# A change to a kernel

A Trainium2 kernel in raw Bass. Each change is traced through the code before it is run; then its result is given, and at the end why.

## The inputs

The reference program's inputs, by name, type and shape:

~~~text
x: float32 [12500, 32]
src: int32 [200000]
dst: int32 [200000]
edge_attr3_2x32: float32 [200000, 2, 32]
edge_attr_4: float32 [200000, 4]
edge_attr_8: float32 [200000, 8]
L0_gnn_W1: float32 [32, 32]
L0_gnn_b1: float32 [32]
L0_gnn_W2s: float32 [32, 64]
L0_gnn_b2s: float32 [64]
L0_gnn_W2d: float32 [32, 64]
L0_gnn_b2d: float32 [64]
L0_gnn_attn: float32 [1, 2, 32]
L2_gnn_W1: float32 [8, 64]
L2_gnn_b1: float32 [64]
L2_gnn_W2: float32 [64, 64]
L2_gnn_b2: float32 [64]
L2_gnn_W3: float32 [64, 256]
L2_gnn_b3: float32 [256]
L2_gnn_Ws: float32 [8, 8]
L2_gnn_Wv: float32 [8, 8]
L3_gnn_w: float32 [4, 32, 32]
L3_gnn_fc_w: float32 [1, 64]
L3_gnn_fc_b: float32 [1]
L3_gnn_bias: float32 [32]
~~~

## The kernel

This version passes the check below. Parts that the changes do not touch are left out, as marked.

~~~python
import concourse.bass as bass
from concourse import mybir
from contextlib import ExitStack
F32 = mybir.dt.float32
I32 = mybir.dt.int32
BF16 = mybir.dt.bfloat16
ALU = mybir.AluOpType
ACT = mybir.ActivationFunctionType
AX = mybir.AxisListType
NODES, REAL_EDGES, FEAT = 12500, 200000, 32
EP = 128
EDGES = EP * 1568
COLS = EDGES // EP
CH = 16
PAIRS = COLS // (2 * CH)
NP = 128
NB = -(-NODES // NP)
TAIL = NODES - (NB - 1) * NP
NPAD = NB * NP
GR = 4
# ... lines 21 to 25 left out
ATT_ROW = ATT_SUMS + HEADS3
class Chain:
    def __init__(self, eng, sem):
        self.eng, self.sem, self.n = eng, sem, 0
    def link(self, ins):
        self.n += 1
        return ins.then_inc(self.sem, 1)
# ... lines 33 to 35 left out
    def until(self, n):
        self.eng.wait_ge(self.sem, n)
    def join(self):
        self.eng.wait_ge(self.sem, self.n)
    def step(self, ins):
        self.link(ins)
        self.join()
    def restart(self):
        if self.n:
            self.join()
            self.eng.sem_clear(self.sem)
            self.n = 0
class Kernel:
    def __init__(self, nc, stack):
        self.nc, self.stack, self.sems, self.used, self.owned = nc, stack, {}, [], 0
    def sem(self, name):
        if name not in self.sems:
            self.sems[name] = self.stack.enter_context(self.nc.semaphore(name))
        if name not in self.used:
            self.used.append(name)
        return self.sems[name]
    def own(self, name):
        self.owned += 1
        return self.stack.enter_context(self.nc.semaphore(f"{name}_{self.owned}"))
# ... lines 60 to 66 left out
    def wait(self, eng, who, sem, value):
        if isinstance(value, int):
            if value > 0:
                eng.wait_ge(sem, value)
            return
        eng.wait_ge(sem, value)
        eng.sem_inc(self.sem("tick_" + who), 1)
def pairs(eng, body, first=0, end=PAIRS, ahead=False):
    if first == 0:
        body(0)
        first = 1
# ... lines 78 to 89 left out
def build(nc, A, out):
    top = ExitStack()
    with top:
        K = Kernel(nc, top)
# ... lines 94 to 97 left out
        def sb(stack, name, shape, dt=F32):
            return stack.enter_context(nc.sbuf_tensor(once(name), shape, dt))
        def ps(stack, name, shape, dt=F32):
            return stack.enter_context(nc.psum_tensor(once(name), shape, dt))
# ... lines 102 to 107 left out
        ones = sb(top, "ones", [128, 128])
        before = sb(top, "before", [128, 128])
        iota_row = sb(top, "iota_row", [128, 128], BF16)
        pbase = sb(top, "pbase", [128, 1])
        node_of = sb(top, "node_of", [NP, NB])
        zbias = sb(top, "zbias", [NP, 128])
# ... lines 114 to 129 left out
        ev_rows = dram("ev_rows", (EDGES + NPAD, 64))
# ... lines 131 to 142 left out
        with ExitStack() as st:
# ... lines 144 to 146 left out
            loaded, made, iotas = K.sem("loaded"), K.sem("made"), K.sem("iotas")
            chain_v, chain_p = K.sem("chain_v"), K.sem("chain_p")
            zeroed = K.sem("zeroed")
            block = st.enter_context(nc.Block())
            @block.sync
            def _(sp):
                sp.dma_start(src_i[:, :], edge_rows(A["src"])).then_inc(loaded, 16)
                sp.dma_start(dst_i[:, :], edge_rows(A["dst"])).then_inc(loaded, 16)
                full = (NB - 1) * NP
                sp.dma_start(x[:, 0:NB - 1, :], A["x"][0:full, :].rearrange("(b l) f -> l b f", l=NP)).then_inc(loaded, 16)
                sp.wait_ge(zeroed, 1)
                sp.dma_start(x[0:TAIL, NB - 1, :], A["x"][full:NODES, :]).then_inc(loaded, 16)
                sp.wait_ge(loaded, 64)
            @block.gpsimd
            def _(pool):
# ... lines 162 to 166 left out
                c.step(nc.gpsimd.memset(before[:, :], 0.0))
                nc.gpsimd.affine_select(out=ident[:, :], in_=ident[:, :], compare_op=ALU.not_equal, fill=1.0,
                                        base=0, pattern=[[-1, 128]], channel_multiplier=1).then_inc(made, 1)
                nc.gpsimd.affine_select(out=before[:, :], in_=before[:, :], compare_op=ALU.is_ge, fill=1.0,
# ... lines 171 to 173 left out
            def _(dve):
                nc.vector.memset(zeros[:, :], 0.0)
                nc.vector.memset(x[:, NB - 1, :], 0.0).then_inc(zeroed, 1)
                nc.vector.memset(zbias[:, :], 0.0)
                nc.vector.memset(ones[:, :], 1.0)
                dve.wait_ge(iotas, 3)
                nc.vector.tensor_copy(node_of[:, :], node_i[:, :])
                nc.vector.tensor_copy(iota_row[:, :], iota_i[:, :])
                nc.vector.tensor_copy(pbase[:, :], pbase_i[:, :])
                dve.wait_ge(made, 2)
                nc.vector.tensor_copy(identb[:, :], ident[:, :])
        K.recycle()
        class EdgeMasks:
            def __init__(self, name, first_keys, last_keys):
                self.first_keys, self.last_keys = first_keys, last_keys
                self.cont = sb(top, "cont_" + name, [EP, COLS])
# ... lines 190 to 196 stand in the diff
                self.nxt_i = sb(st, "nxt_i", [EP, 1], I32)
                self.nxt = sb(st, "nxt", [EP, 1])
                self.prv_i = sb(st, "prv_i", [EP, 1], I32)
                self.prv = sb(st, "prv", [EP, 1])
# ... lines 201 to 207 stand in the diff
                sp.dma_start(self.nxt_i[0:EP - 1, :], self.first_keys[1:EP, :], allow_slow_non_contiguous=True).then_inc(self.edge_in, 16)
                sp.dma_start(self.prv_i[1:EP, :], self.last_keys[0:EP - 1, :], allow_slow_non_contiguous=True).then_inc(self.edge_in, 16)
            def turn(self, pe):
                pe.wait_ge(self.diags, 2)
                for k in range(2):
                    nc.tensor.matmul(self.rows[:, k, 0:EP], ones[0:EP, :], self.diag[:, k, :], start=True, stop=True).then_inc(self.rowed, 1)
            def make(self, dve, c, key_i):
                cont, key, first_seg, length, rows, ends = self.cont, self.key, self.first_seg, self.length, self.rows, self.ends
# ... lines 216 to 221 left out
                if ends:
                    c.link(nc.vector.memset(ends.last_seg[:, COLS - 1:COLS], 1.0))
                    c.link(nc.vector.tensor_tensor_scan(ends.last_seg[:, 0:COLS - 1][:, ::-1], cont[:, 1:COLS][:, ::-1], cont[:, 1:COLS][:, ::-1],
# ... lines 225 to 237 left out
                c.step(nc.vector.tensor_copy(self.fwd_row[:, :], rows[:, 0, 0:EP]))
                c.step(nc.vector.tensor_tensor(self.fwd_all[:, :], self.fwd_row[:, :], rows[:, 1, 0:EP], ALU.mult))
                if ends:
                    c.link(nc.vector.memset(ends.bwd_row[:, 0:1], 0.0))
                    c.step(nc.vector.tensor_copy(ends.bwd_row[:, 1:EP], rows[:, 0, 0:EP - 1]))
                    c.step(nc.vector.tensor_tensor(ends.bwd_all[:, :], ends.bwd_row[:, :], rows[:, 1, 0:EP], ALU.mult))
        class SegmentEnds:
            def __init__(self, st):
                self.first_seg = sb(st, "first_seg", [EP, COLS])
                self.last_seg = sb(st, "last_seg", [EP, COLS])
                self.bwd_row = sb(st, "bwd_row", [128, EP])
                self.bwd_all = sb(st, "bwd_all", [128, EP])
        by_dst = EdgeMasks("dst", edge_rows(A["dst"])[:, 0:1], edge_rows(A["dst"])[:, COLS - 1:COLS])
# ... lines 251 to 256 left out
        def node_stage(begin, finish, n_out=FEAT, operand=None, weights=None, gather=None, normal=None, then=None, stores=None):
# ... lines 258 to 260 left out
            with ExitStack() as st:
# ... lines 262 to 277 left out
                spread_in, zeroed, begun, varied, rooted, renewed, done, stored, chain_v = (K.sem(n) for n in (
                    "spread_in", "zeroed", "begun", "varied", "rooted", "renewed", "done", "stored0", "chain_v"))
                n_turned, n_copied, n_prod, n_taken = ([K.sem(f"{n}{k}") for k in range(2)] for n in ("n_turned", "n_copied", "n_prod", "n_taken"))
# ... lines 281 to 301 left out
                def _(pool):
                    if gather:
                        table, rows, target = gather
                        for g in range(SETS):
                            for b in range(g * SET, (g + 1) * SET):
                                pool.indirect_dma_start(target[:, b, :], None, table,
                                                        bass.IndirectOffsetOnAxis(ap=rows[:, b:b + 1], axis=0)).then_inc(sums_in[g], 16)
# ... lines 309 to 311 left out
                def _(pe):
                    if products and not wide:
                        pe.wait_ge(spread_in, 64 * len(products))
                    for g, at in enumerate(sets):
                        for n, (source, w, outs) in enumerate(products):
# ... lines 317 to 319 left out
                            for q, (b, m) in enumerate(pieces):
                                piece = source[:, at.start + b, :] if wide else source[:, at.start + b:at.start + b + m, :].rearrange("p b f -> p (b f)")
                                last = nc.tensor.transpose(turned_ps[n][0:128 if wide else m * FEAT, q, :], piece, ident[:, :])
                            last.then_inc(n_turned[n], 1)
# ... lines 324 to 326 left out
                            for q, (b, m) in enumerate(pieces):
                                k = 128 if wide else m * FEAT
                                last = nc.tensor.matmul(prod[n][:, b * outs:(b + m) * outs], turned[n][0:k, q, :],
                                                        w if wide else spread_w[n][0:k, 0:m * outs], start=True, stop=True)
                            last.then_inc(n_prod[n], 1)
# ... lines 332 to 355 left out
                def _(dve):
                    c = Chain(dve, chain_v)
                    if products and not wide:
# ... lines 359 to 361 left out
                        dve.sem_inc(zeroed, 1)
# ... lines 363 to 372 left out
                    def before_product(g):
# ... lines 374 to 379 left out
                        dve.sem_inc(begun, 1)
# ... lines 381 to 384 left out
                    for g, at in enumerate(sets):
                        if g + 1 < SETS:
                            before_product(g + 1)
                        if weights is not None:
                            finish(c, at, product_of(0, g, n_out))
                            c.join()
                            dve.sem_inc(n_taken[0], 1)
                        if normal == "after":
                            normalize(g, at)
                        if then:
                            dve.sem_inc(renewed, 1)
                            then[2](c, at, product_of(1, g, then[1]))
                            c.join()
                            dve.sem_inc(n_taken[1], 1)
                        dve.sem_inc(done, 1)
                    c.restart()
            K.recycle()
        def mend_sums(table, width):
            final = edge_rows(table)[:, COLS - 1, :]
            with ExitStack() as st:
# ... lines 405 to 407 left out
                ends = sb(st, "ends", [EP, width])
# ... lines 409 to 411 left out
                loaded, turned, scanned, backed, mended, chain_v = (K.sem(n) for n in (
# ... lines 413 to 416 left out
                def _(sp):
                    sp.dma_start(tails[:, :], final).then_inc(loaded, 16)
                @block.tensor
                def _(pe):
                    pe.wait_ge(loaded, 16)
                    nc.tensor.transpose(turn[:, :], tails[:, :], ident[0:EP, 0:EP]).then_inc(turned, 1)
                    pe.wait_ge(scanned, 1)
                    nc.tensor.transpose(back[:, :], carry_t[:, 0:EP], ident[0:width, 0:width]).then_inc(backed, 1)
                @block.vector
                def _(dve):
# ... lines 427 to 434 left out
                    nc.vector.tensor_tensor(fixed[:, :], back[:, :], ends[:, :], ALU.add).then_inc(mended, 1)
                    c.restart()
                @block.gpsimd
                def _(pool):
                    pool.indirect_dma_start(ends[:, :], None, table, bass.IndirectOffsetOnAxis(ap=by_dst.endrow[:, 0:1], axis=0)).then_inc(got, 16)
                    pool.wait_ge(mended, 1)
                    pool.wait_ge(loaded, 16)
                    pool.indirect_dma_start(table, bass.IndirectOffsetOnAxis(ap=by_dst.endrow[:, 0:1], axis=0), fixed[:, :], None).then_inc(put_back, 16)
                    pool.wait_ge(put_back, 16)
            K.recycle()
        class SegmentSums:
            def __init__(self, st, width, table, beside=None, psum=0):
                self.width, self.table, self.beside = width, edge_rows(table), beside
                if psum:
                    held = [ps(st, f"fresh{k}", [EP, -(-width * (CH + 1) // 512) * 512]) for k in range(psum)]
                    whole = [f[:, 0:width * (CH + 1)].rearrange("p (f c) -> p f c", c=CH + 1) for f in held]
                    self.fresh = [whole[k % psum] for k in range(2)]
                else:
                    self.fresh = [sb(st, f"fresh{k}", [EP, width, CH + 1]) for k in range(2)]
                self.keep = [sb(st, f"keep{k}", [EP, width, CH + 1]) for k in range(2)]
                self.run = [sb(st, f"run{k}", [EP, width, CH + 1]) for k in range(2)]
                self.rows = [sb(st, f"rows{k}", [EP, CH, table.shape[1]]) for k in range(2)]
                self.kept, self.scanned, self.copied = K.sem("kept"), K.sem("scanned"), K.sem("copied")
                self.stored = [K.sem(f"stored{k}") for k in range(2)]
            def message(self, k):
                return self.fresh[k][:, :, 1:CH + 1]
            def start(self):
                for k in range(2):
                    last = nc.vector.memset(self.keep[k][:, :, 0], 0.0)
                return [last, nc.vector.memset(self.run[1][:, :, CH], 0.0)]
            def mask(self, act, t, k):
                K.wait(act, "act", self.scanned, t - 1)
                flags = by_dst.cont[:, cols(t)].unsqueeze(1).to_broadcast([EP, self.width, CH])
                nc.scalar.copy(self.keep[k][:, :, 1:CH + 1], flags).then_inc(self.kept, 1)
            def carry(self, c, k):
                return c.mark(nc.vector.tensor_copy(self.fresh[k][:, :, 0], self.run[1 - k][:, :, CH]))
            def scan(self, dve, c, t, k, carried=False, settle=True):
# ... lines 472 to 476 left out
                K.wait(dve, "dve", self.copied, t - 1)
                flat = lambda ap: ap[:, :, :].rearrange("p f c -> p (f c)")
                nc.vector.tensor_tensor_scan(flat(self.run[k]), flat(self.keep[k]), flat(self.fresh[k]), 0.0,
# ... lines 480 to 482 left out
            def store(self, act, t, k, i):
                K.wait(act, "act", self.scanned, t + 1)
                K.wait(act, "act", self.stored[k], i * 16)
                if self.beside:
                    nc.scalar.copy(self.rows[k][:, :, self.width:], self.beside[k])
                nc.scalar.copy(self.rows[k][:, :, 0:self.width], self.run[k][:, :, 1:CH + 1].rearrange("p f c -> p c f")).then_inc(self.copied, 1)
                K.wait(act, "act", self.copied, t + 1)
                act.dma_start(self.table[:, cols(t), :], self.rows[k][:, :, :]).then_inc(self.stored[k], 16)
            def finish(self, act):
# ... lines 492 to 504 stand in the diff
            def rows(self, k):
                return self.run[k][:, :, 1:CH + 1].rearrange("p f c -> p c f")
            def place(self, pool, nodes, first_rows, table_of_nodes, first_key, scattered):
                for b in range(NB):
                    pool.indirect_dma_start(self.whole, bass.IndirectOffsetOnAxis(ap=first_rows[:, b:b + 1], axis=0),
                                            nodes(b), None).then_inc(scattered, 16)
                pool.indirect_dma_start(self.init[:, :], None, table_of_nodes,
                                        bass.IndirectOffsetOnAxis(ap=first_key, axis=0)).then_inc(scattered, 16)
            PLACED = 16 * (NB + 1)
# ... lines 514 to 520 stand in the diff
                K.wait(act, "act", self.spread, t - 1)
# ... lines 522 to 535 stand in the diff
                neg_first = sb(st, "neg_first", [EP, COLS])
                neg_last = sb(st, "neg_last", [EP, COLS])
                same = sb(st, "same", [EP, COLS + 1])
                run = sb(st, "run", [EP, n_heads, COLS])
                tot = sb(st, "tot", [EP, n_heads, COLS])
                edge_t = sb(st, "edge_t", [n_heads, 2, EP])
                flags_t = sb(st, "flags_t", [n_heads, 4, EP])
                carry_t = sb(st, "carry_t", [n_heads, 2, EP + 1])
                carry = sb(st, "carry", [EP, 2, n_heads])
                turn = ps(st, "turn", [n_heads, 2, 512])
                back = ps(st, "back", [EP, 2, 512])
                tot_done, turned, scanned, backed, shifted, exped, chain_v = (K.sem(n) for n in (
                    "tot_done", "turned", "scanned", "backed", "shifted", "exped", "chain_v"))
# ... lines 549 to 563 left out
                def _(dve):
                    c = Chain(dve, chain_v)
                    def totals(r, flags, op0, op1):
                        for j in range(n_heads):
                            c.link(nc.vector.tensor_tensor_scan(run[:, j, :], flags[:, 0:COLS], e[:, j, :], -BIG if op1 == ALU.max else 0.0, op0, op1))
                        c.join()
                        for j in range(n_heads):
                            c.link(nc.vector.tensor_tensor_scan(tot[:, j, ::-1], flags[:, 1:COLS + 1][:, ::-1], run[:, j, ::-1], -BIG if op1 == ALU.max else 0.0, op0, ALU.max))
                        c.join()
                        dve.sem_inc(tot_done, 1)
# ... lines 574 to 582 left out
                        dve.sem_inc(scanned, 1)
# ... lines 584 to 610 left out
        def load(pairs_):
            loaded = K.sem("loaded")
            with nc.Block() as block:
                @block.sync
                def _(sp):
                    for target, source in pairs_:
                        sp.dma_start(target, source, allow_slow_non_contiguous=True).then_inc(loaded, 16)
                    sp.wait_ge(loaded, 16 * len(pairs_))
            K.recycle()
        def on_all(ap, n=NP):
            return ap.unsqueeze(0).to_broadcast([n, ap.shape[0]])
        ends_stack = ExitStack()
        dst_ends = SegmentEnds(ends_stack)
        e0 = ExitStack()
        alpha = sb(e0, "alpha", [EP, HEADS0, COLS])
        lo_s = sb(e0, "lo_s", [EP, COLS], BF16)
        hi_s = sb(e0, "hi_s", [EP, COLS], BF16)
        fd_stack = ExitStack()
        f_d = sb(fd_stack, "f_d", [NP, NB, 64])
        with ExitStack() as st:
# ... lines 631 to 635 left out
            def project(c, at, product):
                for half, f in enumerate((f_s, f_d)):
                    side = slice(64 * half, 64 * half + 64)
                    c.link(nc.vector.tensor_tensor(f[:, at, :], product[:, :, side], bias[:, side].unsqueeze(1).to_broadcast([NP, SET, 64]), ALU.add))
            node_stage(lambda c, at: None, project, 128, h, w[:, :], normal="before",
                       stores=lambda at: [(node_rows(tab_s0)[:, at, :], f_s[:, at, :]), (node_rows(tab_d0)[:, at, :], f_d[:, at, :])])
        FILL = 6272
        PIECES = COLS * 64 // FILL + COLS * HEADS3 // FILL
        EARLY = 12
        with ExitStack() as st:
            lo_d = sb(st, "lo_d", [EP, COLS], BF16)
            hi_d = sb(st, "hi_d", [EP, COLS], BF16)
            bits = sb(st, "bits", [EP, COLS], I32)
            attn = sb(st, "attn", [EP, 64])
# ... lines 650 to 674 stand in the diff
            def _(sp):
                sp.dma_start(attn[:, :], on_all(A["L0_gnn_attn"].rearrange("a h f -> (a h f)"), EP)).then_inc(loaded, 16)
                for k in range(2):
                    sp.dma_start(idx[k][:, :], src_rows[:, cols(k)]).then_inc(idx_in[k], 16)
                by_dst.load(sp)
                def body(i):
                    for k in range(2):
# ... lines 682 to 690 left out
            def _(pool):
# ... lines 692 to 699 left out
                pool.wait_ge(cleared, 16 * PIECES)
                pool.wait_ge(starts, 1)
                ev.place(pool, lambda b: f_d[:, b, :], first_dst, tab_d0, dst_i[:, 0:1], placed)
                pairs(pool, body, first=EARLY)
            @block.scalar
            def _(act):
                zeroed_pieces = 0
                def bring(t, k, i):
                    K.wait(act, "act", scored, t - 1)
                    K.wait(act, "act", stored[k], i * 16 + 16)
                    act.dma_start(en_back[k][:, :, :], edge_rows(en_rows)[:, cols(t), :]).then_inc(back_in[k], 16)
                    ev.load(act, t, k)
                for k in range(2):
                    act.wait_ge(idx_in[k], 16)
                for table, width in ((ev_rows, 64), (own_rows, HEADS3)):
                    filled = edge_rows(table[0:EDGES, :]).rearrange("p c f -> p (c f)")
                    for n in range(COLS * width // FILL):
                        act.dma_start(filled[:, n * FILL:(n + 1) * FILL].rearrange("p (n r) -> p n r", r=zeros.shape[1]),
                                      zeros[:, :].unsqueeze(1).to_broadcast([EP, FILL // zeros.shape[1], zeros.shape[1]])).then_inc(cleared, 16)
                        zeroed_pieces += 1
                        act.wait_ge(cleared, 16 * zeroed_pieces)
                act.wait_ge(placed, ev.PLACED)
                bring(0, 0, 0)
                bring(1, 1, 0)
                ev.lay(act, 0, 0, 0)
# ... lines 725 to 730 stand in the diff
                            bring(t + 2, k, i + 1)
                pairs(act, body, ahead=True)
            @block.tensor
# ... lines 734 to 756 stand in the diff
                    c.step(nc.vector.tensor_scalar(bits[:, :], key[:, :], 7, None, ALU.arith_shift_right))
                    c.step(nc.vector.tensor_copy(hi[:, :], bits[:, :]))
# ... lines 759 to 777 stand in the diff
                    if base is not None:
                        c.link(nc.vector.tensor_copy(base[:, :], start_of[:, :]))
                    c.step(nc.vector.tensor_scalar(has[:, :], counts[:, :], 0.0, None, ALU.is_gt))
                    c.step(nc.vector.scalar_tensor_tensor(start_of[:, :], start_of[:, :], -float(EDGES), has[:, :], ALU.add, ALU.mult))
                    c.step(nc.vector.tensor_scalar(start_of[:, :], start_of[:, :], float(EDGES), None, ALU.add))
                    c.step(nc.vector.tensor_scalar(end_f[:, :], has[:, :], -1.0, 1.0, ALU.mult, ALU.add))
                    c.step(nc.vector.tensor_tensor(end_f[:, :], end_f[:, :], node_of[:, :], ALU.mult))
                    c.step(nc.vector.tensor_tensor(start_of[:, :], start_of[:, :], end_f[:, :], ALU.add))
                    c.step(nc.vector.tensor_copy(first[:, :], start_of[:, :]))
                    dve.sem_inc(starts, 1)
                    c.restart()
                def count_dst(i):
                    for k in range(2):
                        t = 2 * i + k
                        K.wait(dve, "dve", counted, t - 1)
                        hot(lo_d, hi_d, t, k)
                pairs(dve, count_dst)
                prefix(0, first_dst, last_dst, has_dst, None)
                dve.wait_ge(placed, ev.PLACED)
# ... lines 797 to 811 stand in the diff
                        K.wait(dve, "dve", scored, t + 1)
                        c.restart()
                pairs(dve, body)
                prefix(1, first_src, last_src, has_src, base_src)
        fd_stack.close()
        K.recycle()
        segment_softmax(alpha, HEADS0, 1e-9)
        with ExitStack() as st:
# ... lines 820 to 825 left out
            hot_lo = [sb(st, f"hot_lo{k}", [EP, CH, 128], BF16) for k in range(2)]
            hot_hi = [sb(st, f"hot_hi{k}", [EP, CH, NB], BF16) for k in range(2)]
# ... lines 828 to 836 left out
            ends = [sb(st, f"ends{k}", [EP, CH, 2], I32) for k in range(2)]
            place_ps = ps(st, "place_ps", [NP, NB])
            turn_ps = [ps(st, f"turn_ps{k}", [NP, GR, 128], BF16) for k in range(2)]
            own_ps = ps(st, "own_ps", [EP, GR, EP])
            cross_ps = ps(st, "cross_ps", [EP, 2, 512])
            rank_ps = [ps(st, f"rank_ps{k}", [EP, GR, NB]) for k in range(2)]
            S = SegmentSums(st, FEAT, sums)
            rows_in = [K.sem(f"rows_in{k}") for k in range(2)]
            sent = [K.own(f"sent{k}") for k in range(2)]
            (shifted, exped, multiplied, hots, turned, turned_sb, samed, copied_same, ranked, selected, placed, place_out, posed,
             chain_v, triangle) = (K.sem(n) for n in (
                 "shifted", "exped", "multiplied", "hots", "turned", "turned_sb", "samed", "copied_same", "ranked",
                 "selected", "placed", "place_out", "posed", "chain_v", "triangle"))
# ... lines 850 to 863 left out
            def _(pool):
                def body(i):
                    for k in range(2):
                        t = 2 * i + k
                        K.wait(pool, "pool", posed, t + 1)
                        for g in range(CH):
                            pool.indirect_dma_start(by_src, bass.IndirectOffsetOnAxis(ap=pos_i[k][:, g:g + 1], axis=0),
                                                    ends[k][:, g, :], None).then_inc(sent[k], 16)
# ... lines 872 to 875 left out
            def _(pe):
                def turn(n, k, q):
                    K.wait(pe, "pe", turned_sb, n - 1)
                    for g in range(GR):
                        last = nc.tensor.transpose(turn_ps[q % 2][:, g, 0:EP], hot_lo[k][:, q * GR + g, :], identb[0:EP, 0:EP])
                    last.then_inc(turned, 1)
                def rank(n, k, q):
# ... lines 883 to 885 left out
                    for b in range(GR):
# ... lines 887 to 891 left out
                        last = nc.tensor.matmul(o, own_same[s][:, b, :], hot_hi[k][:, q * GR + b, :], start=False, stop=True)
                    last.then_inc(ranked, 1)
                def body(i):
                    for k in range(2):
                        for q in range(GROUPS):
# ... lines 897 to 900 left out
                            elif not known_ge(t, last_chunk):
                                K.wait(pe, "pe", hots, t + 2)
# ... lines 903 to 909 left out
                            for a in range(GR - 1):
                                bank, at = cross(a, a + 1)
                                later = hot_tb[q][:, a + 1:GR, :].rearrange("p c e -> p (c e)")
                                last = nc.tensor.matmul(cross_ps[:, bank, at:at + (GR - 1 - a) * EP], hot_tb[q][:, a, :], later, start=True, stop=True)
                            last.then_inc(samed, 1)
                            K.wait(pe, "pe", place_out, n + 1)
                            nc.tensor.matmul(place_ps[:, :], ident[:, :], place_sb[q][:, :], start=True, stop=False)
                            for g in range(GR):
                                last = nc.tensor.matmul(place_ps[:, :], hot_lo[k][:, q * GR + g, :], hot_hi[k][:, q * GR + g, :],
                                                        start=False, stop=g == GR - 1)
                            last.then_inc(placed, 1)
# ... lines 921 to 925 left out
                K.wait(pe, "pe", hots, 1)
# ... lines 927 to 967 left out
            def _(dve):
# ... lines 969 to 978 left out
                def hot(t, k):
                    K.wait(dve, "dve", ranked, (t - 1) * GROUPS)
                    nc.vector.tensor_tensor(hot_lo[k][:, :, :], iota_row[0:EP, :].unsqueeze(1).to_broadcast([EP, CH, 128]),
                                            lo_s[:, cols(t)].unsqueeze(2).to_broadcast([EP, CH, 128]), ALU.is_equal)
                    nc.vector.tensor_tensor(hot_hi[k][:, :, :], iota_row[0:EP, 0:NB].unsqueeze(1).to_broadcast([EP, CH, NB]),
                                            hi_s[:, cols(t)].unsqueeze(2).to_broadcast([EP, CH, NB]), ALU.is_equal).then_inc(hots, 1)
# ... lines 985 to 1000 left out
                def send(t, k, i):
# ... lines 1002 to 1006 left out
                    dve.sem_inc(posed, 1)
                def body(i):
                    for k in range(2):
# ... lines 1010 to 1023 left out
                        if not first_chunk(t):
                            summed = add_exps(t - 1, 1 - k)
# ... lines 1026 to 1070 left out
        def gather_rows(st):
            idx = [sb(st, f"idx{k}", [EP, CH], I32) for k in range(2)]
            rows = [sb(st, f"hs{k}", [EP, CH, FEAT]) for k in range(2)]
            idx_in = [K.sem(f"idx_in{k}") for k in range(2)]
# ... lines 1075 to 1098 left out
        with ExitStack() as st:
            rows, gathered, load_idx, gather = gather_rows(st)
# ... lines 1101 to 1109 left out
            key_in, b3_in, weights_in, parts_in, blank, split = (K.sem(n) for n in ("key_in", "b3_in", "weights_in", "parts_in", "blank", "split"))
            laid, chain_v = K.sem("laid"), K.sem("chain_v")
# ... lines 1112 to 1125 left out
            def _(sp):
# ... lines 1127 to 1130 left out
                sp.dma_start(b3[:, :], A["L2_gnn_b3"].unsqueeze(0)).then_inc(b3_in, 16)
# ... lines 1132 to 1156 left out
            def _(act):
                def body(i):
                    for k in range(2):
# ... lines 1160 to 1162 left out
                        nc.scalar.copy(S.message(k), rows[k][:, :, :].rearrange("p c f -> p f c")).then_inc(laid, 1)
# ... lines 1164 to 1167 left out
            def _(dve):
# ... lines 1169 to 1181 left out
                dve.sem_inc(split, 1)
# ... lines 1183 to 1204 left out
        with ExitStack() as st:
            rows, gathered, load_idx, gather = gather_rows(st)
# ... lines 1207 to 1224 left out
            radial_in = [K.sem(f"radial_in{k}") for k in range(2)]
            (turned, turned_sb, hid1, act1, hid2, act2, tpw, taken, chain_v, chain_odd, used, scaled, widened, prepared, sh_in) = (
                K.sem(n) for n in ("turned", "turned_sb", "hid1", "act1", "hid2", "act2", "tpw", "taken", "chain_v", "chain_odd", "used",
# ... lines 1228 to 1249 left out
            def _(pe):
# ... lines 1251 to 1254 left out
                def hidden1(t):
                    K.wait(pe, "pe", turned_sb, t + 1)
                    K.wait(pe, "pe", act2, 2 * t)
                    for a in range(2):
                        for b in range(4):
                            last = nc.tensor.matmul(hid_ps[:, a, b * EP:(b + 1) * EP], w1[:, a * 4 + b, :], radial_t[:, :], start=True, stop=True)
                        last.then_inc(hid1, 1)
# ... lines 1262 to 1264 left out
                def products(t, k, q):
# ... lines 1266 to 1269 left out
                    for j in range(2):
# ... lines 1271 to 1273 left out
                        last = nc.tensor.matmul(o, ones_b[:, :], b3_rows[:, :, :].rearrange("p o n -> p (o n)"), start=False, stop=True)
                    last.then_inc(tpw, 1)
# ... lines 1276 to 1294 left out
            def _(act):
# ... lines 1296 to 1309 left out
                def widen(t, k, i):
# ... lines 1311 to 1316 left out
                    nc.scalar.copy(zv_wide[k][:, :, :, :, :].rearrange("p c i u w -> p (c i u) w"),
                                   zv[k][:, :, :, :].rearrange("p c i u -> p (c i u)").unsqueeze(2).to_broadcast([EP, CH * 3 * MUL, MUL])).then_inc(widened, 1)
# ... lines 1319 to 1339 left out
            def _(dve):
# ... lines 1341 to 1346 left out
                def prepare(c, t, k, i):
# ... lines 1348 to 1352 left out
                    nc.vector.tensor_tensor(zv[k][:, :, :, :], hv.rearrange("p c u i -> p c i u"),
                                            sh0.unsqueeze(3).to_broadcast([EP, CH, 3, MUL]), ALU.mult).then_inc(scaled, 1)
                    c.link(nc.vector.tensor_tensor(zz[k][:, :, 0, :], hs, sh0.to_broadcast([EP, CH, MUL]), ALU.mult))
                    return c.mark(nc.vector.tensor_tensor(hv1[:, :, :, :], hv, sh1(t), ALU.mult))
                def dot(c, t, k, multiplied):
                    c.until(multiplied)
                    K.wait(dve, "dve", scaled, t + 1)
                    dve.sem_inc(prepared, 1)
# ... lines 1361 to 1363 left out
                def body(i):
                    for k in range(2):
# ... lines 1366 to 1379 left out
                        for q in range(4):
# ... lines 1381 to 1399 left out
                            if q:
                                total(q - 1, done)
                                summed = c.n
# ... lines 1403 to 1415 left out
                        dve.sem_inc(used, 1)
# ... lines 1417 to 1438 left out
        def mend_attention():
            wide = FEAT + 1
            heads = [wide, HEADS3, EP]
            with ExitStack() as st:
                tails = sb(st, "tails", [EP, ATT_ROW])
                ends = sb(st, "ends", [EP, ATT_ROW])
                fixed = sb(st, "fixed", [EP, ATT_ROW])
                both = sb(st, "both", [EP, 2, HEADS3, wide])
# ... lines 1447 to 1458 left out
                loaded, arranged, turned, shifted, exped, scanned, backed, mended, chain_v = (K.sem(n) for n in (
# ... lines 1460 to 1463 left out
                def _(sp):
                    sp.dma_start(tails[:, :], edge_rows(sums3)[:, COLS - 1, :]).then_inc(loaded, 16)
                @block.tensor
                def _(pe):
                    pe.wait_ge(arranged, 1)
                    for n in range(2):
                        for j in range(HEADS3):
                            last = nc.tensor.transpose(turn[:, n, j, 0:EP], both[:, n, j, :], ident[0:EP, 0:EP])
                    last.then_inc(turned, 1)
                    pe.wait_ge(scanned, 1)
                    for n, row in enumerate((carry, carry_top)):
                        for j in range(HEADS3):
                            last = nc.tensor.transpose(back[:, n, j * 64:j * 64 + wide], row[:, j, 0:EP], ident[0:wide, 0:wide])
                    last.then_inc(backed, 1)
# ... lines 1478 to 1484 left out
                def _(dve):
# ... lines 1486 to 1493 left out
                    dve.wait_ge(loaded, 16)
# ... lines 1495 to 1497 left out
                    dve.sem_inc(arranged, 1)
# ... lines 1499 to 1506 left out
                    dve.sem_inc(shifted, 1)
# ... lines 1508 to 1512 left out
                    dve.sem_inc(scanned, 1)
# ... lines 1514 to 1522 left out
                    dve.sem_inc(shifted, 1)
# ... lines 1524 to 1532 left out
                    dve.sem_inc(mended, 1)
                    c.restart()
                @block.gpsimd
                def _(pool):
                    pool.indirect_dma_start(ends[:, :], None, sums3, bass.IndirectOffsetOnAxis(ap=by_src_masks.endrow[:, 0:1], axis=0)).then_inc(got, 16)
                    pool.wait_ge(mended, 1)
                    pool.wait_ge(loaded, 16)
# ... lines 1540 to 1542 left out
        with ExitStack() as st:
            idx = [sb(st, f"idx{k}", [EP, CH, 2], I32) for k in range(2)]
            rows = [sb(st, f"hs{k}", [EP, CH, FEAT + HEADS3]) for k in range(2)]
# ... lines 1546 to 1555 left out
            idx_in = [K.sem(f"idx_in{k}") for k in range(2)]
            gathered = [K.own(f"gathered{k}") for k in range(2)]
            masked, shifted, exped, scored, used, turned, started, chain_v = (
                K.sem(n) for n in ("masked", "shifted", "exped", "scored", "used", "turned", "started", "chain_v"))
# ... lines 1560 to 1570 left out
            def _(pool):
                own.place(pool, lambda b: a_src[:, b, :], first_src, tab_a3, first_key[:, 0:1], placed)
                def body(i):
                    for k in range(2):
                        t = 2 * i + k
                        K.wait(pool, "pool", idx_in[k], i * 16 + 16)
                        K.wait(pool, "pool", scored, t - 1)
# ... lines 1578 to 1583 left out
            def _(act):
# ... lines 1585 to 1589 left out
                def body(i):
                    for k in range(2):
                        t = 2 * i + k
                        K.wait(act, "act", shifted, t - 1)
                        nc.scalar.copy(no_cont_h[k][:, :, 1:CH + 1],
                                       no_cont[:, cols(t)].unsqueeze(1).to_broadcast([EP, HEADS3, CH])).then_inc(masked, 1)
# ... lines 1596 to 1604 left out
                        nc.scalar.copy(turned_rows[k][:, :, :], rows[k][:, :, 0:FEAT].rearrange("p c f -> p f c")).then_inc(turned, 1)
# ... lines 1606 to 1612 left out
                        nc.scalar.copy(S.keep[k][:, 0:ATT, 1:CH + 1].rearrange("p (h f) c -> p h f c", h=HEADS3),
                                       rescale.unsqueeze(2).to_broadcast([EP, HEADS3, FEAT, CH])).then_inc(S.kept, 1)
# ... lines 1615 to 1618 left out
            def _(dve):
# ... lines 1620 to 1630 left out
                dve.sem_inc(started, 1)
                c.restart()
                def body(i):
                    for k in range(2):
# ... lines 1635 to 1641 left out
                        dve.sem_inc(scored, 1)
                        c.step(nc.vector.scalar_tensor_tensor(score[:, :, 1:CH + 1], score_in[:, :, :], 0.2, score_in[:, :, :], ALU.mult, ALU.max))
                        K.wait(dve, "dve", masked, t + 1)
                        K.wait(dve, "dve", S.copied, t - 1)
# ... lines 1646 to 1650 left out
                        dve.sem_inc(shifted, 1)
# ... lines 1652 to 1657 left out
                        dve.sem_inc(used, 1)
# ... lines 1659 to 1705 left out
~~~

## The check

Each version is built for the chip and then run in the instruction-level simulator with its race detector on. The run must end, and the outputs must be finite and agree with the reference within bounds. A version can fail by a data race, a semaphore race, a deadlock, NaN or inf, wrong values, a read of memory that it has not written, or a refusal by the build. The simulator fills memory that was never written with NaN and refuses most reads of bytes that still belong to an earlier tile.

## Change 1, to the kernel above

~~~diff
--- before.py
+++ after.py
@@ -190,7 +190,7 @@
                 self.endrow = sb(top, "endrow_" + name, [EP, 1], I32)
                 self.fwd_row = sb(top, "fwd_row_" + name, [128, EP])
                 self.fwd_all = sb(top, "fwd_all_" + name, [128, EP])
-            def scratch(self, st, ends=None):
+            def scratch(self, st, ends=None, rows=None):
                 self.ends = ends
                 self.first_seg = ends.first_seg if ends else sb(st, "first_seg", [EP, COLS])
                 self.key = sb(st, "key", [EP, COLS])
@@ -201,7 +201,7 @@
                 self.goes_on = sb(st, "goes_on", [EP, 4])
                 self.length = sb(st, "length", [EP, 1])
                 self.diag = sb(st, "diag", [EP, 2, EP])
-                self.rows = ps(st, "rows", [128, 2, 512])
+                self.rows = ps(st, "rows", [128, 2, 512]) if rows is None else rows
                 self.edge_in, self.filled, self.diags, self.rowed = (K.sem(n) for n in ("edge_in", "edge_filled", "edge_diags", "edge_rowed"))
             def load(self, sp):
                 sp.wait_ge(self.filled, 1)
@@ -492,13 +492,19 @@
                 for k in range(2):
                     act.wait_ge(self.stored[k], 16 * PAIRS)
         class Spread:
-            def __init__(self, st, width, table, masks):
-                self.masks = masks
+            def __init__(self, st, width, table, masks, psum=False):
+                self.masks, self.psum = masks, psum
                 self.width, self.whole, self.table = width, table, edge_rows(table[0:EDGES, :])
                 self.raw = [sb(st, f"raw{k}", [EP, CH, width]) for k in range(2)]
-                self.fresh = [sb(st, f"sfresh{k}", [EP, width, CH + 1]) for k in range(2)]
                 self.keep = [sb(st, f"skeep{k}", [EP, width, CH + 1]) for k in range(2)]
-                self.run = [sb(st, f"srun{k}", [EP, width, CH + 1]) for k in range(2)]
+                if psum:
+                    held = ps(st, "sheld", [EP, -(-width * (CH + 1) // 512) * 512])
+                    whole = held[:, 0:width * (CH + 1)].rearrange("p (f c) -> p f c", c=CH + 1)
+                    self.fresh = self.run = [whole, whole]
+                    self.freed = K.sem("spread_freed")
+                else:
+                    self.fresh = [sb(st, f"sfresh{k}", [EP, width, CH + 1]) for k in range(2)]
+                    self.run = [sb(st, f"srun{k}", [EP, width, CH + 1]) for k in range(2)]
                 self.init = sb(st, "sinit", [EP, width])
                 self.raw_in = [K.sem(f"raw_in{k}") for k in range(2)]
                 self.laid, self.spread = K.sem("spread_laid"), K.sem("spread_done")
@@ -514,7 +520,8 @@
             def start(self):
                 for k in range(2):
                     last = nc.vector.memset(self.keep[k][:, :, 0], 0.0)
-                return [last, nc.vector.tensor_copy(self.run[1][:, :, CH], self.init[:, :])]
+                first = self.fresh[0][:, :, 0] if self.psum else self.run[1][:, :, CH]
+                return [last, nc.vector.tensor_copy(first, self.init[:, :])]
             def load(self, eng, t, k):
                 eng.dma_start(self.raw[k][:, :, :], self.table[:, cols(t), :]).then_inc(self.raw_in[k], 16)
             def lay(self, act, t, k, i):
@@ -522,14 +529,19 @@
                 flags = self.masks.cont[:, cols(t)].unsqueeze(1).to_broadcast([EP, self.width, CH])
                 nc.scalar.copy(self.keep[k][:, :, 1:CH + 1], flags)
                 K.wait(act, "act", self.raw_in[k], i * 16 + 16)
+                if self.psum:
+                    K.wait(act, "act", self.freed, t + 1)
                 nc.scalar.copy(self.fresh[k][:, :, 1:CH + 1], self.raw[k][:, :, :].rearrange("p c f -> p f c")).then_inc(self.laid, 1)
             def scan(self, dve, c, t, k):
-                c.step(nc.vector.tensor_copy(self.fresh[k][:, :, 0], self.run[1 - k][:, :, CH]))
+                if not self.psum:
+                    c.step(nc.vector.tensor_copy(self.fresh[k][:, :, 0], self.run[1 - k][:, :, CH]))
                 K.wait(dve, "dve", self.laid, t + 1)
                 flat = lambda ap: ap[:, :, :].rearrange("p f c -> p (f c)")
                 nc.vector.tensor_tensor_scan(flat(self.run[k]), flat(self.keep[k]), flat(self.fresh[k]), 0.0,
                                              ALU.mult, ALU.add).then_inc(self.spread, 1)
                 K.wait(dve, "dve", self.spread, t + 1)
+            def free(self, dve):
+                nc.vector.tensor_copy(self.fresh[0][:, :, 0], self.run[0][:, :, CH]).then_inc(self.freed, 1)
         def segment_softmax(e, n_heads, floor):
             with ExitStack() as st:
                 neg_cont = sb(st, "neg_cont", [EP, COLS + 1])
@@ -650,25 +662,27 @@
             idx = [sb(st, f"idx{k}", [EP, CH], I32) for k in range(2)]
             en = [sb(st, f"en{k}", [EP, CH, 64]) for k in range(2)]
             en_back = [sb(st, f"en_back{k}", [EP, CH, 64]) for k in range(2)]
-            zw = sb(st, "zw", [EP, CH, 64])
+            zw = ps(st, "zw", [EP, CH, 64])
+            fifth = sb(st, "fifth", [EP, CH, 64])
+            iota_ps = ps(st, "iota_ps", [EP, 512])
             hot_lo = [sb(st, f"hot_lo{k}", [EP, CH, 128], BF16) for k in range(2)]
             hot_hi = [sb(st, f"hot_hi{k}", [EP, CH, NB], BF16) for k in range(2)]
             counts = sb(st, "counts", [NP, NB])
             block_tot = sb(st, "block_tot", [NP, NB])
             start_of = sb(st, "start_of", [NP, NB])
             end_f = sb(st, "end_f", [NP, NB])
-            cnt_ps = [ps(st, f"cnt_ps{k}", [NP, NB]) for k in range(2)]
-            tot_ps = ps(st, "tot_ps", [NP, NB])
-            pre_ps = ps(st, "pre_ps", [NP, NB])
-            ev = Spread(st, 64, ev_rows, by_dst)
-            by_dst.scratch(st, dst_ends)
+            cnt_ps = ps(st, "cnt_ps", [NP, 512])[:, 0:NB]
+            sum_ps = ps(st, "sum_ps", [NP, 512])
+            tot_ps, pre_ps = sum_ps[:, 0:NB], sum_ps[:, 128:128 + NB]
+            ev = Spread(st, 64, ev_rows, by_dst, psum=True)
+            by_dst.scratch(st, dst_ends, zw[:, :, :].rearrange("p (n c) f -> p n (c f)", n=2))
             idx_in = [K.sem(f"idx_in{k}") for k in range(2)]
             gathered = [K.own(f"gathered{k}") for k in range(2)]
             placed = K.own("placed")
             stored = [K.sem(f"stored{k}") for k in range(2)]
             back_in = [K.sem(f"back_in{k}") for k in range(2)]
-            cleared, scored, hots, counted, copied, summed, starts, chain_v, loaded = (
-                K.sem(n) for n in ("cleared", "scored", "hots", "counted", "copied", "summed", "starts", "chain_v", "loaded"))
+            cleared, added, tilted, scored, hots, counted, copied, summed, starts, chain_v, loaded = (
+                K.sem(n) for n in ("cleared", "added", "tilted", "scored", "hots", "counted", "copied", "summed", "starts", "chain_v", "loaded"))
             block = st.enter_context(nc.Block())
             src_rows = edge_rows(A["src"])
             @block.sync
@@ -725,6 +739,8 @@
                 def body(i):
                     for k in range(2):
                         t = 2 * i + k
+                        K.wait(act, "act", added, t + 1)
+                        nc.scalar.mul(fifth[:, :, :], zw[:, :, :], 0.2).then_inc(tilted, 1)
                         if not known_ge(t, 2 * PAIRS - 1):
                             ev.lay(act, t + 1, 1 - k, i + k)
                         if not known_ge(t, 2 * PAIRS - 2):
@@ -734,23 +750,24 @@
             def _(pe):
                 by_dst.turn(pe)
                 for q in range(2):
-                    nc.tensor.matmul(cnt_ps[q][:, :], zbias[:, :], zbias[:, 0:NB], start=True, stop=False)
+                    nc.tensor.matmul(cnt_ps, zbias[:, :], zbias[:, 0:NB], start=True, stop=False)
                     def body(i):
                         for k in range(2):
                             t = 2 * i + k
                             K.wait(pe, "pe", hots, t + 1 + q * (2 * PAIRS))
                             for g in range(CH):
-                                last = nc.tensor.matmul(cnt_ps[q][:, :], hot_lo[k][:, g, :], hot_hi[k][:, g, :], start=False, stop=False)
+                                last = nc.tensor.matmul(cnt_ps, hot_lo[k][:, g, :], hot_hi[k][:, g, :], start=False, stop=False)
                             last.then_inc(counted, 1)
                     pairs(pe, body)
-                    nc.tensor.matmul(cnt_ps[q][:, :], zbias[:, :], zbias[:, 0:NB], start=False, stop=True).then_inc(counted, 1)
+                    nc.tensor.matmul(cnt_ps, zbias[:, :], zbias[:, 0:NB], start=False, stop=True).then_inc(counted, 1)
                     pe.wait_ge(copied, q + 1)
-                    nc.tensor.matmul(tot_ps[:, :], ones[:, :], counts[:, :], start=True, stop=True)
-                    nc.tensor.matmul(pre_ps[:, :], before[:, :], counts[:, :], start=True, stop=True).then_inc(summed, 1)
+                    nc.tensor.matmul(tot_ps, ones[:, :], counts[:, :], start=True, stop=True)
+                    nc.tensor.matmul(pre_ps, before[:, :], counts[:, :], start=True, stop=True).then_inc(summed, 1)
             @block.vector
             def _(dve):
                 c = Chain(dve, chain_v)
                 by_dst.make(dve, c, dst_i[:, :])
+                c.link(nc.vector.tensor_copy(iota_ps[:, 0:128], iota_row[0:EP, :]))
                 for key, lo, hi in ((src_i, lo_s, hi_s), (dst_i, lo_d, hi_d)):
                     c.step(nc.vector.tensor_scalar(bits[:, :], key[:, :], 127, None, ALU.bitwise_and))
                     c.step(nc.vector.tensor_copy(lo[:, :], bits[:, :]))
@@ -759,19 +776,19 @@
                 dve.wait_ge(loaded, 16)
                 c.restart()
                 def hot(lo, hi, t, k):
-                    nc.vector.tensor_tensor(hot_lo[k][:, :, :], iota_row[0:EP, :].unsqueeze(1).to_broadcast([EP, CH, 128]),
+                    nc.vector.tensor_tensor(hot_lo[k][:, :, :], iota_ps[:, 0:128].unsqueeze(1).to_broadcast([EP, CH, 128]),
                                             lo[:, cols(t)].unsqueeze(2).to_broadcast([EP, CH, 128]), ALU.is_equal)
-                    nc.vector.tensor_tensor(hot_hi[k][:, :, :], iota_row[0:EP, 0:NB].unsqueeze(1).to_broadcast([EP, CH, NB]),
+                    nc.vector.tensor_tensor(hot_hi[k][:, :, :], iota_ps[:, 0:NB].unsqueeze(1).to_broadcast([EP, CH, NB]),
                                             hi[:, cols(t)].unsqueeze(2).to_broadcast([EP, CH, NB]), ALU.is_equal).then_inc(hots, 1)
                 def prefix(q, first, last, has, base):
                     dve.wait_ge(counted, (q + 1) * (2 * PAIRS + 1))
-                    c.step(nc.vector.tensor_copy(counts[:, :], cnt_ps[q][:, :]))
+                    c.step(nc.vector.tensor_copy(counts[:, :], cnt_ps))
                     dve.sem_inc(copied, 1)
                     dve.wait_ge(summed, q + 1)
-                    c.step(nc.vector.tensor_copy(block_tot[:, :], tot_ps[:, :]))
+                    c.step(nc.vector.tensor_copy(block_tot[:, :], tot_ps))
                     c.link(nc.vector.memset(start_of[:, 0:1], 0.0))
                     c.step(nc.vector.tensor_tensor_scan(start_of[:, 1:NB], ones[:, 0:NB - 1], block_tot[:, 0:NB - 1], 0.0, ALU.mult, ALU.add))
-                    c.step(nc.vector.tensor_tensor(start_of[:, :], start_of[:, :], pre_ps[:, :], ALU.add))
+                    c.step(nc.vector.tensor_tensor(start_of[:, :], start_of[:, :], pre_ps, ALU.add))
                     c.step(nc.vector.scalar_tensor_tensor(end_f[:, :], start_of[:, :], -1.0, counts[:, :], ALU.add, ALU.add))
                     c.step(nc.vector.tensor_scalar(end_f[:, :], end_f[:, :], 0.0, None, ALU.max))
                     c.link(nc.vector.tensor_copy(last[:, :], end_f[:, :]))
@@ -797,15 +814,19 @@
                 for ins in ev.start():
                     c.link(ins)
                 c.restart()
+                dve.sem_inc(ev.freed, 1)
                 def body(i):
                     for k in range(2):
                         t = 2 * i + k
                         K.wait(dve, "dve", counted, t + 2 * PAIRS)
-                        hot(lo_s, hi_s, t, k)
                         ev.scan(dve, c, t, k)
                         K.wait(dve, "dve", back_in[k], i * 16 + 16)
                         c.step(nc.vector.tensor_tensor(zw[:, :, :], en_back[k][:, :, :], ev.rows(k), ALU.add))
-                        c.step(nc.vector.scalar_tensor_tensor(zw[:, :, :], zw[:, :, :], 0.2, zw[:, :, :], ALU.mult, ALU.max))
+                        dve.sem_inc(added, 1)
+                        ev.free(dve)
+                        hot(lo_s, hi_s, t, k)
+                        K.wait(dve, "dve", tilted, t + 1)
+                        c.step(nc.vector.tensor_tensor(zw[:, :, :], zw[:, :, :], fifth[:, :, :], ALU.max))
                         c.step(nc.vector.tensor_tensor(zw[:, :, :], zw[:, :, :], attn[:, :].unsqueeze(1).to_broadcast([EP, CH, 64]), ALU.mult))
                         nc.vector.tensor_reduce(alpha[:, :, cols(t)].rearrange("p h c -> p c h"),
                                                 zw[:, :, :].rearrange("p c (h f) -> p c h f", h=HEADS0), AX.X, ALU.add).then_inc(scored, 1)
~~~

### Trace

1. The diff, hunk by hunk.
- `scratch` takes `rows=None`; `self.rows` is the caller's view if given.
- `Spread.__init__` takes `psum`. `sheld` has 64·17 = 1088 fp32, rounded to 1536 (6 KiB); `fresh` and `run` become one buffer; semaphore `spread_freed` is new.
- `start` puts `init` in column 0 of that buffer. `lay` waits for `freed`. `scan` drops the carry copy. `free` makes it later.
- Edge stage: `zw` goes to PSUM, `fifth` and `iota_ps` are new, the two `cnt_ps` become one, `tot_ps` and `pre_ps` share `sum_ps`, and `rows` is a view of `zw`. Semaphores `added` and `tilted` are new.
- ACT body: `nc.scalar.mul` from `zw` into `fifth` before `lay`.
- PE: the single `cnt_ps` for both q.
- DVE: copies `iota_row` into `iota_ps`; `hot` reads it; `hot` moves behind the add; the 0.2 step is split between ACT and DVE.

2. PSUM space. `zw` is 16·64·4 = 4096 bytes (2 banks), `iota_ps` 2048 (1), `cnt_ps` 2048 (1), `sum_ps` 2048 (1), `sheld` 6144 (3). The total is 16384 bytes, exactly the 16 KiB per partition the Trainium skill's PSUM page gives. Does something in `top` hold PSUM? The later stage with `place_ps`, two `turn_ps`, `own_ps`, `cross_ps` and two `rank_ps` needs 1+2+1+2+2 = 8 banks if each tensor takes whole banks, which suggests that `top` holds none. All new sizes are multiples of 2 KiB, so from offset 0 each tensor starts on a bank: `zw` 0–1, `iota_ps` 2, `cnt_ps` 3, `sum_ps` 4, `sheld` 5–7. In SBUF `fifth` replaces `zw`, and two `sfresh` and two `srun` vanish; use falls.

3. The `rows` view. `"p (n c) f -> p n (c f)", n=2` gives [128, 2, 512], one bank per n, so `turn` writes 128 columns in bank 0 and in bank 1 as before. Could the later add into `zw` meet these uses? `make` reads `rows` into `fwd_row`, `fwd_all`, `bwd_row`, `bwd_all` by `c.step`, on DVE, long before the main loop, and PE touches `zw` only in `turn`. No overlap.

4. Operand legality. The page allows VectorE one PSUM tensor input. The add reads `en_back` (SBUF) and `ev.rows` (PSUM); the max reads `zw` and `fifth`; the mult `zw` and `attn`; `hot` reads `iota_ps` and `lo`; the scan reads `keep` (SBUF) and `fresh` (PSUM). The old `scalar_tensor_tensor` that named `zw` twice is gone. The new PSUM writes are all fp32, among them add, scan, free, the `iota_ps` copy, and ACT's `lay`. GpSimd and DMA touch none of these; `init` and `raw` stay in SBUF. Matmul outputs stay within one bank each.

5. In-place scan. `run` and `fresh` are the same address sequence, so element n is written where element n was read, and no later input is overwritten early. `keep[:, :, 0]` is 0, so each feature restarts from column 0 of `fresh`, the carry. Columns 1..16 then hold the sums.

6. The carry by hand. `start` writes `init` to column 0, `c.restart()` joins it, then `dve.sem_inc(ev.freed, 1)` makes freed 1. `lay(0)` waits for freed ≥ 1 and writes 1..16, laid 1. DVE `scan(0)` waits for laid ≥ 1, spread 1, the add is a `c.step`, added 1, `free` copies column 16 to column 0, freed 2. `lay(1)` waits for freed ≥ 2. At t = 50: lay needs 51, made by free(49). At t = 97: lay needs 98, made by free(96); free(97) makes 99.
Does `scan(t+1)` read column 0 before `free(t)` lands? Laid t+2 comes after ACT's wait for freed t+2, which `free` raises on completion. The chain orders it through ACT.

7. Does `lay(t+1)` overwrite sums the add(t) still reads? The add is joined before `free` issues, and `lay` waits for `free`. `keep[1-k]` is protected by the unchanged wait on `spread` at t−1. After `free`, DVE touches banks 2 and 0–1 only until the next scan, so ACT's write in 5–7 meets no DVE access. The increment from free(97) has no waiter; the passing first block likewise ends on an unsignalled `identb` copy that later blocks read, so the block end must settle engines before `recycle`.

8. `zw` and `fifth`. added t+1 follows the add's join; ACT reads `zw`, tilted t+1 on completion. Meanwhile DVE runs `free` (banks 5–7) and `hot` (bank 2), never 0–1. It then waits for tilted t+1 before the max. ACT overwrites `fifth` for t+1 only after added t+2, beyond the joined max(t). The next add comes after scored t+1 is waited for. At t = 0, 50 and 97 the waits are 1, 51 and 98, each with one matching increment; a second increment of either semaphore cannot precede its wait's release.

9. Deadlock. ACT at t waits for added t+1, needing laid t+1 and back_in of t. `lay(0)`, `bring(0)` and `bring(1)` come before the loop; `lay(t+1)` and `bring(t+2)` come in body t. `bring(t+2)` waits for scored t+1, needing tilted, which ACT issued earlier in that body; freed t+2 needs only DVE's `free`, placed before the tilted wait. No cycle is formed.

10. `hot` moved. Its slot was read by chunk t−2, counted 99+t−1 = t+98, the value the wait at the top of the body gives. PE waits for hots t+1+98, so later issue only delays PE. `prefix(1)` waits for 198 = 2·99. `iota_ps` is linked and settled by `c.restart()` before the first `hot`; all 98 or 128 columns read are written.

11. Shared counting banks. PE reaches the q = 1 `start=True` after `pe.wait_ge(copied, 1)`, raised after DVE's joined copy of `cnt_ps`. While DVE reads `pre_ps` in bank 4, PE writes bank 3. The second write to bank 4 waits for copied 2. `tot_ps` and `pre_ps` are single finished matmuls in disjoint columns; the second `start=True` clears bits, not data, and matmuls complete in program order, so `summed` covers both.

12. Values: max(z, 0.2z) is unchanged, and iota 0..127 is exact in fp32. The riskiest access is ACT's `lay` into the one `sheld` buffer; `K.wait(act, "act", self.freed, t + 1)` closes it. What remains is the exact PSUM fill, resting on unseen allocations. The forecast is a pass.

Verdict before the run: it passes the check (chance of passing: 84 in 100).

### Result

The version passed the check. It also gave the right result on a Trainium2 chip.

## Why change 1 passed

A near version failed with a data race:

~~~text
PsumBankConflict: PSUM bank conflict (core 0): Activation WRITE(sheld) and the earlier DVE WRITE(sheld) both use PSUM bank 5, partitions 0-31, and nothing orders them: the earlier instruction is DVE instruction #324 and engine Activation is only synchronized with DVE instructions through #321.
Prior Instruction I-1713 : DVE TensorCopy out=[dt.float32@sheld_set:[[1536, 128], [17, 64]]] in=[dt.float32@sinit_set:[[64, 128], [1, 64]]]  update:S[chain_v]++1
Current Instruction I-1284 : ACT TensorCopy wait:S[raw_in0]>=16 out=[dt.float32@sheld_set+1:[[1536, 128], [17, 64], [1, 16]]] in=[dt.float32@raw0_set:[[1024, 128], [1, 64], [64, 16]]]  update:S[spread_laid]++1
~~~

From that version to this one:

~~~diff
--- before.py
+++ after.py
@@ -531,5 +531,5 @@
                 K.wait(act, "act", self.raw_in[k], i * 16 + 16)
                 if self.psum:
-                    K.wait(act, "act", self.freed, t)
+                    K.wait(act, "act", self.freed, t + 1)
                 nc.scalar.copy(self.fresh[k][:, :, 1:CH + 1], self.raw[k][:, :, :].rearrange("p c f -> p f c")).then_inc(self.laid, 1)
             def scan(self, dve, c, t, k):
@@ -815,4 +815,5 @@
                     c.link(ins)
                 c.restart()
+                dve.sem_inc(ev.freed, 1)
                 def body(i):
                     for k in range(2):
~~~

The weak place is the first trip. `fresh` and `run` are now the one PSUM buffer `sheld`: `start` writes `init` into column 0 from DVE, while ACT's `ev.lay(act, 0, 0, 0)` writes columns 1 to 16. The columns differ but the banks do not, and the message's checker rejects unordered accesses to one bank; the Trainium skill's PSUM page likewise guards by bank and quadrant, not by address.

In the near version `K.wait(act, "act", self.freed, t)` has value 0 at t = 0, and `if value > 0:` emits no wait. The message shows it: I-1713 copies `sinit` into `sheld`, I-1284 writes `sheld_set+1` with only `raw_in0` named, in bank 5, and ACT is synchronised with DVE only through #321 while the copy is #324. Both wait for `placed`, which does not order them against each other.

Now `dve.sem_inc(ev.freed, 1)` follows `c.restart()`, which joins the copy, and ACT waits for `t + 1`. For t = 1 and later both versions wait for the same `free(t-1)`: count t without the extra increment, t + 1 with it. Inside the loop, the joined add and then `free` complete before the next `lay`.

The trace in hindsight. Step 6 decided it: freed is 1 before `lay(0)`, 2 after `free(0)`, 51 after `free(49)`, 98 after `free(96)` and 99 at the end, which recounts correctly over 98 chunks. Step 7 closed the overwrite after the add. The total of 16384 bytes in step 2 also recounts. Step 2 rested on left-out allocations, and its doubt about the full PSUM is settled by the build and the run; the message's bank 5 for `sheld` agrees with its layout. Step 7's remark that the block end must settle engines was an inference; the result shows no failure from it.

To carry over. When a carry buffer and its input become one PSUM tensor, check that the first trip's wait is not zero and that it covers the initial write, since different columns of one bank still need an order between engines.
